# A change to a kernel

A Trainium2 kernel in Tile. Each change is traced through the code before it is run; then its result is given, and at the end why.

## The inputs

From the reference program:

~~~python
kernel_name = 'mk_prb_d2_jaxref_r8_587b2d'
~~~

The reference program's inputs, by name, type and shape:

~~~text
L0_attn_query: float32 [4, 1024, 128]
L0_attn_key: float32 [4, 256, 128]
L0_attn_value: float32 [4, 256, 128]
L0_attn_in_proj_weight: float32 [384, 128]
L0_attn_out_proj_weight: float32 [128, 128]
L0_ffn_w_gate: float32 [352, 128]
L0_ffn_w_up: float32 [352, 128]
L0_ffn_w_down: float32 [128, 352]
L1_attn_Wq: float32 [128, 128]
L1_attn_Wk: float32 [128, 128]
L1_attn_Wv: float32 [128, 128]
L1_attn_Wo: float32 [128, 128]
L1_attn_bo: float32 [128]
L1_attn_Wconv: float32 [128, 128, 3]
L1_ffn_gate_w: float32 [128, 8]
L1_ffn_bias: float32 [8]
L1_ffn_up_w: float32 [8, 128, 512]
L1_ffn_up_b: float32 [8, 512]
L1_ffn_down_w: float32 [8, 512, 128]
L1_ffn_down_b: float32 [8, 128]
L1_ffn_sw_up: float32 [128, 512]
L1_ffn_sb_up: float32 [512]
L1_ffn_sw_down: float32 [512, 128]
L1_ffn_sb_down: float32 [128]
~~~

## The kernel

This version passes the check below. Parts that the changes do not touch are left out, as marked.

~~~python
from contextlib import ExitStack
import concourse.bass as bass
import concourse.tile as tile
from concourse import mybir
from concourse._compat import with_exitstack
from concourse.masks import make_identity
F32 = mybir.dt.float32
I32 = mybir.dt.int32
BF = mybir.dt.bfloat16
AF = mybir.ActivationFunctionType
# ... lines 11 to 16 stand in the diff
class Stream:
    def __init__(self, gen, total):
        self.gen, self.total, self.done, self.live = gen, total, 0.0, True
    def step(self):
        try:
            self.done += next(self.gen) or 0.0
        except StopIteration:
            self.live = False
def weave(*streams):
    streams = [s for s in streams if s is not None]
    while True:
        live = [s for s in streams if s.live]
        if not live:
            return
        min(live, key=lambda s: s.done / s.total).step()
@with_exitstack
def block_kernel(ctx: ExitStack, tc: tile.TileContext, a: dict, out: bass.AP):
    nc = tc.nc
    x_in = a["L0_attn_query"]
    B, T, E = x_in.shape
    H = 16
    D = E // H
    G = 4
    NT = T // P
# ... lines 41 to 58 stand in the diff
    count = [0]
    def mk(pool, shape, dtype, tag):
        count[0] += 1
        return pool.tile(shape, dtype, tag=tag, name=f"{tag}_{count[0]}")
    def const(shape, dtype, tag):
        return mk(cp, shape, dtype, tag)
    def big():
        return mk(p_big, [P, 2, 512], F32, "big")
    def misc():
        return mk(p_misc, [P, 512], F32, "misc")
    ident = const([P, P], F32, "ident")
    make_identity(nc, ident)
    identb = const([P, P], BF, "identb")
    nc.vector.tensor_copy(identb, ident)
    def mask(tag, width, base, step, cm):
        m = const([P, width], BF, tag)
        nc.gpsimd.memset(m, 0.0)
        nc.gpsimd.affine_select(
            out=m, in_=m, pattern=[[step, width]], compare_op=ALU.is_ge,
            fill=NEG, base=base, channel_multiplier=cm,
        )
        return m
    m0_q = mask("m0_q", P, 0, -1, 1)
    m1_q = [mask(f"m1_q{r}", 48, r, -3, 1) for r in range(3)]
    eps_c = const([P, NT, 1], F32, "eps_c")
# ... lines 84 to 91 stand in the diff
    VW = D + 1
    vaugs = []
    for layer, nkt in ((0, NT), (1, -(-TK1 // P))):
        pair = []
        for i in range(2):
            v = const([P, nkt, H * VW + 32], F32, f"vaug{layer}{i}")
            nc.vector.memset(v, 0.0)
            nc.vector.memset(
                v[:, :, : H * VW].rearrange("p j (h r) -> p j h r", r=VW)[:, :, :, D : D + 1], 1.0
            )
            pair.append(v)
        vaugs.append(pair)
    NSQ, NSK = 4, 3
    sqs, sks = [], []
    for i in range(NSQ):
        t_ = const([P, G, 512], BF, f"sq{i}")
        nc.vector.memset(t_, 0.0)
        sqs.append(t_)
    for i in range(NSK):
        t_ = const([P, G, T], BF, f"sk{i}")
        nc.vector.memset(t_, 0.0)
        nc.vector.memset(t_[96:99], 1.0)
        sks.append(t_)
    def load_x(b):
        x = const([P, NT, E], F32, f"x{b}")
        nc.sync.dma_start(out=x, in_=x_in[b].rearrange("(t p) e -> p t e", p=P))
        return x
    xs = [load_x(b) for b in range(B)]
    nat_in = mk(ring, [P, 3, E], F32, "ring")
    nc.sync.dma_start(out=nat_in, in_=a["L0_attn_in_proj_weight"].rearrange("(s p) e -> p s e", p=P))
    nat_wg = mk(ring, [P, 3, E], F32, "ring")
    nat_wu = mk(ring, [P, 3, E], F32, "ring")
    for nat, src in ((nat_wg, a["L0_ffn_w_gate"]), (nat_wu, a["L0_ffn_w_up"])):
        nc.sync.dma_start(out=nat[:, 0:2, :], in_=src[0:256, :].rearrange("(s p) e -> p s e", p=P))
# ... lines 126 to 153 stand in the diff
        return ps[:cols, :rows]
    def plain_w(tag, src):
        w = const([P, E], F32, tag)
        nc.vector.tensor_copy(w, transposed(src, P, P))
        return w
    def quant(dst, src, npart, nb):
        sc = mk(w2, [P, nb], F32, "qsc")[:npart]
        rs = mk(w2, [P, nb], F32, "qrs")[:npart]
        m = mk(w1, [P, nb, 16], F32, "qm")[:npart]
        mi = m.bitcast(I32)
        nc.vector.tensor_reduce(sc, src, axis=AX.X, op=ALU.max, apply_absolute_value=True)
        nc.vector.tensor_scalar(sc, sc, 1.0 / 6.0, 1e-12, ALU.mult, ALU.max)
        nc.vector.reciprocal(rs, sc)
        nc.vector.tensor_scalar(rs, rs, 1.0 - 2.0**-22, None, ALU.mult)
        nc.vector.tensor_tensor(dst, src, rs.unsqueeze(2).to_broadcast([npart, nb, 16]), ALU.mult)
        nc.vector.tensor_scalar(
            mi, dst.bitcast(I32), 0x7F800000, 0x00400000, ALU.bitwise_and, ALU.bitwise_or
        )
        nc.vector.tensor_scalar(m, m, 1.5, None, ALU.max)
        nc.vector.scalar_tensor_tensor(dst, dst, 2.0**-22, m, ALU.mult, ALU.add)
        nc.vector.tensor_tensor(dst, dst, m, ALU.subtract)
        nc.vector.scalar_tensor_tensor(
            dst, dst, 2.0**22, sc.unsqueeze(2).to_broadcast([npart, nb, 16]), ALU.mult, ALU.mult
        )
    def blocks(ap):
        return ap.rearrange("p (n k) -> p n k", k=16)
# ... lines 180 to 182 left out
    wgu = [const([P, INTER], F32, "wg"), const([P, INTER], F32, "wu")]
    for w, nat in zip(wgu, (nat_wg, nat_wu)):
        r = INTER - 256
        full = blocks(nat[:, 0:2, :].rearrange("p s e -> p (s e)"))
        quant(full, full, P, 16)
        quant(blocks(nat[:r, 2, :]), blocks(nat[:r, 2, :]), r, 8)
        for s, (i0, n) in enumerate(ICH):
            nc.scalar.copy(w[:, i0 : i0 + n], transposed(nat[:n, s, :], n, P))
    wd = const([P, len(ICH), E], F32, "wd")
    quant(blocks(nat_wd), blocks(nat_wd), P, INTER // 16)
    for s, (i0, n) in enumerate(ICH):
        nc.scalar.copy(wd[:n, s, :], transposed(nat_wd[:, i0 : i0 + n], P, n))
    def load_nat(name):
        nat = mk(ring, [P, E], F32, "ring")
# ... lines 197 to 201 left out
    wv1 = plain_w("wv1", load_nat("L1_attn_Wv"))
    wo1 = plain_w("wo1", load_nat("L1_attn_Wo"))
    nat_conv = mk(ring, [P, E, 3], F32, "ring")
    nc.sync.dma_start(out=nat_conv, in_=a["L1_attn_Wconv"])
# ... lines 206 to 222 stand in the diff
            nc.vector.bn_aggr(mv[:, t, :], st[:, t, :])
        nc.gpsimd.tensor_tensor(rstd, mv[:, :, 1:2], eps_c, ALU.add)
        nc.gpsimd.tensor_tensor(rstd, rstd, mhalf, ALU.pow)
        for t in range(NT):
            nc.vector.tensor_scalar(
                xn[:, t, :], x[:, t, :], mv[:, t, 0:1], rstd[:, t, :], ALU.subtract, ALU.mult
            )
        return xn
    def transpose_tokens(dst, src):
        for q in range(NT // 4):
            ps = misc()
            for t in range(4):
# ... lines 235 to 248 stand in the diff
            self.tk = TK1 if layer else T
            self.vis = Causal1() if layer else Causal0()
            self.vaug = vaugs[layer][b % 2]
            self.sk = {}
            self.ons = None
        def project(self, wq, wk, wv, srcq, srck):
# ... lines 255 to 279 stand in the diff
                for s_, (j, kp) in enumerate(kts):
                    nc.tensor.matmul(
                        ps[:kp, s_ * P : (s_ + 1) * P], srck[:, j * P : j * P + kp], wv,
                        start=True, stop=True,
                    )
                for kp in (P, kts[-1][1]) if kts[-1][1] < P else (P,):
                    some = [(s_, j) for s_, (j, n) in enumerate(kts) if n == kp]
                    s0, j1, n = some[0][0], some[0][1], len(some)
                    nc.vector.tensor_copy(
                        self.vaug[:kp, j1 : j1 + n, : H * VW].rearrange(
                            "p j (h r) -> p j h r", r=VW
                        )[:, :, :, 0:D],
                        ps[:kp, s0 * P : (s0 + n) * P].rearrange("p (j h d) -> p j h d", h=H, d=D),
                    )
                yield 1
    class Causal0:
        def by_query(self, i):
            return (i + 1) * P, i * P, m0_q
        def by_key(self, c):
            for j in range(4 * c + 4):
                q0 = max(c * 512, j * P)
                yield j, P, q0, P if j >= 4 * c else 0, 0, -1
    class Causal1:
# ... lines 303 to 306 left out
        def by_key(self, c):
            for j in range(-(-TK1 // P)):
                kp = min(P, TK1 - j * P)
                q0, q1 = max(c * 512, 3 * P * j), (c + 1) * 512
                if q0 >= q1:
                    continue
# ... lines 313 to 315 left out
    class Unit:
        def __init__(self, ph, g, c):
            self.ph, self.g, self.c = ph, g, c
        def load(self):
            ph, g, c = self.ph, self.g, self.c
# ... lines 321 to 344 left out
        def maxima(self):
            sq, sk, c = self.sq, self.sk, self.c
            neg = mk(w2, [P, G, 4], F32, "neg")
            for t in range(4):
                kc, k0, m = self.ph.vis.by_query(4 * c + t)
                nh = 4 if kc <= 256 else 2 if kc <= 512 else 1
                for h0 in range(0, G, nh):
# ... lines 352 to 358 left out
                    for hh in range(nh):
                        h = h0 + hh
                        lhs = sq[:96, h, t * P : (t + 1) * P]
                        for n0 in range(0, kc, 512):
                            n1 = min(n0 + 512, kc)
# ... lines 364 to 370 left out
                    nc.vector.tensor_reduce(
                        neg[:, h0 : h0 + nh, t : t + 1], pv_[:, :, :kc],
                        axis=AX.X, op=ALU.max, negate=True,
# ... lines 374 to 377 left out
            flat = neg.rearrange("p h t -> p (h t)")
# ... lines 379 to 391 left out
        def weighted(self):
            ph, g, c, sq, sk = self.ph, self.g, self.c, self.sq, self.sk
            pv = mk(p_pv, [P, 512], F32, "pv")
            keys = list(ph.vis.by_key(c))
            def front(key):
                j, kp, q0, w, base, cm = key
# ... lines 398 to 400 left out
                for h0 in range(0, G, nh):
# ... lines 402 to 405 left out
                    for hh in range(nh):
                        nc.tensor.matmul(
                            ps[:kp, hh, :n], sk[:, h0 + hh, j * P : j * P + kp],
                            sq[:, h0 + hh, q0 - c * 512 : 512], start=True, stop=True,
                        )
                    nc.scalar.activation(pr[:kp, :, :n], ps[:kp, :, :n], AF.Exp, scale=SCALE)
                    if w:
                        nc.gpsimd.affine_select(
                            out=pr[:kp, :, :w], in_=pr[:kp, :, :w], pattern=[[0, nh], [1, w]],
                            compare_op=ALU.is_ge, fill=0.0, base=base, channel_multiplier=cm,
                        )
                    out_ += [pr[:, hh, :] for hh in range(nh)]
                    yield nh * n
                queue.append((key, out_))
            def back(key, prs):
                j, kp, q0, w, base, cm = key
                n = (c + 1) * 512 - q0
                for h in range(G):
                    h9 = (g * G + h) * VW
                    nc.tensor.matmul(
                        pv[32 * h : 32 * h + 32, q0 - c * 512 : 512],
                        ph.vaug[:kp, j, h9 : h9 + 32], prs[h][:kp, :n],
# ... lines 428 to 430 left out
            for key in keys:
                yield from front(key)
                if len(queue) > 1:
                    back(*queue.pop(0))
            while queue:
                back(*queue.pop(0))
# ... lines 437 to 443 stand in the diff
                    ps[:, t * P : (t + 1) * P], osb[:, t * P : (t + 1) * P], ident
                )
            v = ps.rearrange("p (t h r) -> p t h r", r=32, h=G)
            rs = mk(w2, [P, 4, G, 1], F32, "rsum")
            nc.vector.reciprocal(rs, v[:, :, :, D : D + 1])
            nc.vector.tensor_tensor(
                ph.ons[:, 4 * c : 4 * c + 4, 4 * g : 4 * g + 4, :],
                v[:, :, :, 0:D], rs.to_broadcast([P, 4, G, D]), ALU.mult,
            )
            yield 0
            if g == G - 1:
                self.finish()
        def finish(self):
            ph, c = self.ph, self.c
            wo = wo1 if ph.layer else wo0
            x = xs[ph.b]
            ps = misc()
            for t in range(4):
                nc.tensor.transpose(
                    ps[:, t * P : (t + 1) * P],
                    ph.ons[:, 4 * c + t, :, :].rearrange("p h d -> p (h d)"), ident,
                )
            oT = mk(w2, [P, 512], F32, "osb")
            nc.scalar.copy(oT, ps)
            ps = misc()
            for t in range(4):
                nc.tensor.matmul(
                    ps[:, t * P : (t + 1) * P], oT[:, t * P : (t + 1) * P], wo, start=True, stop=True
                )
# ... lines 473 to 506 stand in the diff
            yield 1
            for t in (tp, tp + 1):
                ps = misc()
                hq = mk(w2, [P, len(ICH), P], F32, "hq")
                for s, (i0, n) in enumerate(ICH):
                    nc.tensor.transpose(ps[:n, s * P : (s + 1) * P], hh[:, t % 2, i0 : i0 + n], ident)
                full = INTER // P
                nc.scalar.copy(hq[:, :full, :], ps[:, : full * P].rearrange("p (s q) -> p s q", q=P))
                n = ICH[-1][1]
                nc.scalar.copy(hq[:n, full, :], ps[:n, full * P : (full + 1) * P])
                ps = misc()
                for s, (i0, n) in enumerate(ICH):
                    nc.tensor.matmul(
                        ps[:, :E], hq[:n, s, :], wd[:n, s, :], start=s == 0, stop=s == len(ICH) - 1
# ... lines 521 to 536 stand in the diff
        x3 = xnT[:, : 3 * n].rearrange("p (n r) -> p n r", r=3)
        for r in range(3):
            nc.tensor.matmul(ps[:, :n], wconv[:, r, :], x3[:, :, r], start=r == 0, stop=r == 2)
        nc.vector.tensor_copy(kt[:, 0:1], xnT[:, 0:1])
# ... lines 541 to 645 stand in the diff
    order = [ph0[0], ph0[1], ph1[0], ph0[2], ph1[1], ph0[3], ph1[2], ph1[3]]
    units = [Unit(ph, g, c) for ph in order for g in range(G) for c in range(NC)]
    N, LEAD, U = len(units), 2, G * NC
    where = {id(ph): i * U for i, ph in enumerate(order)}
# ... lines 650 to 673 stand in the diff
            best = None
            for s in main:
                if s.live and (best is None or s.done / s.total < best[0]):
                    best = (s.done / s.total, s)
            for n0, n1, s in side:
                if s.live:
                    f = s.done / s.total * (n1 - n0 + 1) - (n - n0)
                    if (f < 1.0 or n >= n1) and (best is None or f < best[0]):
                        best = (f, s)
# ... lines 683 to 692 stand in the diff
    import concourse.bacc as _bacc
    import concourse.tile as _tile
    from concourse import mybir as _mybir
    from concourse.bass_utils import run_bass_kernel_spmd as _run
    nc = _bacc.Bacc("TRN2", target_bir_lowering=False, num_devices=1)
    arrays, args = {}, {}
# ... lines 699 to 709 stand in the diff
        block_kernel(tc, args, out)
    r = _run(nc, [arrays], core_ids=[0])
    return r.results[0]["out_0_dram"]
~~~

## The check

Each version is built for the chip and then run in the instruction-level simulator with its race detector on. The run must end, and the outputs must be finite and agree with the reference within bounds. A version can fail by a data race, a semaphore race, a deadlock, NaN or inf, wrong values, a read of memory that it has not written, or a refusal by the build. The simulator fills memory that was never written with NaN and refuses most reads of bytes that still belong to an earlier tile. Tile gives a tile its slot at its first write; tiles of one tag take their slots in the order in which the code first writes them, while other ready work may be reordered; a deadlock over slots is found when the kernel is built.

## Change 1, to the kernel above

~~~diff
--- before.py
+++ after.py
@@ -11,6 +11,7 @@
 ALU = mybir.AluOpType
 AX = mybir.AxisListType
 PSUM = bass.MemoryType.PSUM
+AFTER = mybir.DependencyInfo(mybir.DependencyClass.Sync, mybir.DependencyReason.DATA)
 P = 128
 NEG = -1e30
 EPS = 1e-5
@@ -41,18 +42,26 @@
     NC = T // 512
     INTER = a["L0_ffn_w_gate"].shape[0]
     TK1 = (T - 3) // 3 + 2
-    NE = a["L1_ffn_up_w"].shape[0]
-    IE = a["L1_ffn_up_w"].shape[2]
+    NE = a["L1_ffn_gate_w"].shape[1]
+    IE = a["L1_ffn_sw_up"].shape[1]
     NI = IE // P
     ICH = [(i, min(P, INTER - i)) for i in range(0, INTER, P)]
     SCALE = float(D) ** -0.5
+    WROW = a["wall"].shape[1]
+    GROUPS = [(0, 1), (2, 3)]
+    ntiles = lambda nb: (2 * T * nb + NE * (P - 1)) // P
+    MAXT = max(ntiles(len(g_)) for g_ in GROUPS)
     cp = ctx.enter_context(tc.tile_pool(name="const", bufs=1))
     w1 = ctx.enter_context(tc.tile_pool(name="w1", bufs=1))
     w2 = ctx.enter_context(tc.tile_pool(name="w2", bufs=2))
     ring = ctx.enter_context(tc.tile_pool(name="ring", bufs=4))
-    wst = ctx.enter_context(tc.tile_pool(name="wst", bufs=B))
-    dram = ctx.enter_context(tc.tile_pool(name="dram", bufs=2, space=bass.MemoryType.DRAM))
-    dramw = ctx.enter_context(tc.tile_pool(name="dramw", bufs=B, space=bass.MemoryType.DRAM))
+    xk = ctx.enter_context(tc.tile_pool(name="xk", bufs=2))
+    spl = ctx.enter_context(tc.tile_pool(name="spl", bufs=6))
+    gp = ctx.enter_context(tc.tile_pool(name="gp", bufs=1))
+    wring = ctx.enter_context(tc.tile_pool(name="wring", bufs=5))
+    hring = ctx.enter_context(tc.tile_pool(name="hring", bufs=4))
+    dram = ctx.enter_context(tc.tile_pool(name="dram", bufs=3, space=bass.MemoryType.DRAM))
+    dram1 = ctx.enter_context(tc.tile_pool(name="dram1", bufs=1, space=bass.MemoryType.DRAM))
     p_big = ctx.enter_context(tc.tile_pool(name="p_big", bufs=3, space=PSUM))
     p_misc = ctx.enter_context(tc.tile_pool(name="p_misc", bufs=1, space=PSUM))
     p_pv = ctx.enter_context(tc.tile_pool(name="p_pv", bufs=1, space=PSUM))
@@ -84,8 +93,19 @@
     nc.gpsimd.memset(eps_c, EPS)
     mhalf = const([P, NT, 1], F32, "mhalf")
     nc.gpsimd.memset(mhalf, -0.5)
-    ones_row = const([1, P], F32, "ones_row")
-    nc.gpsimd.memset(ones_row, 1.0)
+    ones_b = const([P, P], BF, "ones_b")
+    nc.vector.memset(ones_b, 1.0)
+    below = const([P, P], BF, "below")
+    nc.gpsimd.affine_select(
+        out=below, in_=ones_b, pattern=[[1, P]], compare_op=ALU.is_gt,
+        fill=0.0, base=0, channel_multiplier=-1,
+    )
+    zrow = const([P, 1, P], F32, "zrow")
+    nc.vector.memset(zrow, 0.0)
+    iota_p = const([P, 1], F32, "iota_p")
+    nc.gpsimd.iota(iota_p, [[0, 1]], base=0, channel_multiplier=1, allow_small_or_imprecise_dtypes=True)
+    iota_j = const([P, MAXT], F32, "iota_j")
+    nc.gpsimd.iota(iota_j, [[1, MAXT]], base=0, channel_multiplier=0, allow_small_or_imprecise_dtypes=True)
     rev = const([P, NT, NE], F32, "rev")
     for e in range(NE):
         nc.gpsimd.memset(rev[:, :, e : e + 1], float(NE - e))
@@ -126,28 +146,18 @@
         nc.sync.dma_start(out=nat[: INTER - 256, 2, :], in_=src[256:INTER, :])
     nat_wd = mk(ring, [P, INTER], F32, "ring")
     nc.sync.dma_start(out=nat_wd, in_=a["L0_ffn_w_down"])
-    upw = const([P, NE + 1, IE], F32, "upw")
-    downw = const([P, NE + 1, NI, E], F32, "downw")
-    nc.gpsimd.dma_start(out=upw[:, NE, :], in_=a["L1_ffn_sw_up"])
-    nc.gpsimd.dma_start(out=downw[:, NE, :, :], in_=a["L1_ffn_sw_down"].rearrange("(c p) h -> p c h", p=P))
-    for e in range(0, NE, 4):
-        nc.gpsimd.dma_start(
-            out=upw[:, e : e + 4, :], in_=a["L1_ffn_up_w"][e : e + 4].rearrange("e h i -> h e i")
-        )
-    for e in range(0, NE, 4):
-        nc.gpsimd.dma_start(
-            out=downw[:, e : e + 4, :, :].rearrange("p e c h -> p (e c) h"),
-            in_=a["L1_ffn_down_w"][e : e + 4].rearrange("e (c p) h -> p (e c) h", p=P),
-        )
+    s_up = const([P, IE], F32, "s_up")
+    s_down = const([P, NI, E], F32, "s_down")
+    nc.gpsimd.dma_start(out=s_up, in_=a["L1_ffn_sw_up"])
+    nc.gpsimd.dma_start(out=s_down, in_=a["L1_ffn_sw_down"].rearrange("(c p) h -> p c h", p=P))
     gate_w = const([P, NE], F32, "gate_w")
     nc.sync.dma_start(out=gate_w, in_=a["L1_ffn_gate_w"])
-    gate_b = const([1, NE], F32, "gate_b")
-    nc.sync.dma_start(out=gate_b, in_=a["L1_ffn_bias"].unsqueeze(0))
+    gate_b = const([NE, 1], F32, "gate_b")
+    nc.sync.dma_start(out=gate_b, in_=a["L1_ffn_bias"].unsqueeze(1))
     bo_bc = const([P, E], F32, "bo_bc")
     nc.sync.dma_start(out=bo_bc, in_=a["L1_attn_bo"].unsqueeze(0).to_broadcast([P, E]))
-    db9 = const([NE + 1, E], F32, "db9")
-    nc.sync.dma_start(out=db9[0:NE, :], in_=a["L1_ffn_down_b"])
-    nc.sync.dma_start(out=db9[NE : NE + 1, :], in_=a["L1_ffn_sb_down"].unsqueeze(0))
+    sb_bc = const([P, E], F32, "sb_bc")
+    nc.sync.dma_start(out=sb_bc, in_=a["L1_ffn_sb_down"].unsqueeze(0).to_broadcast([P, E]))
     def transposed(src, rows, cols):
         ps = misc()
         nc.tensor.transpose(ps[:cols, :rows], src, ident[:rows, :rows])
@@ -206,17 +216,15 @@
     wconv = const([P, 3, E], F32, "wconv")
     for r in range(3):
         nc.vector.tensor_copy(wconv[:, r, :], transposed(nat_conv[:, :, r], P, P))
-    NB = (NE + 1) * NI
-    nat_ub = mk(ring, [NB, P], F32, "ring")
-    nc.sync.dma_start(out=nat_ub[0 : NE * NI, :], in_=a["L1_ffn_up_b"].rearrange("e (c p) -> (e c) p", p=P))
-    nc.sync.dma_start(out=nat_ub[NE * NI : NB, :], in_=a["L1_ffn_sb_up"].rearrange("(c p) -> c p", p=P))
-    upb = const([P, NB], F32, "upb")
-    nc.vector.tensor_copy(upb, transposed(nat_ub, NB, P))
-    def layernorm(x):
+    nat_ub = mk(ring, [NI, P], F32, "ring")
+    nc.sync.dma_start(out=nat_ub, in_=a["L1_ffn_sb_up"].rearrange("(c p) -> c p", p=P))
+    s_ub = const([P, NI], F32, "s_ub")
+    nc.vector.tensor_copy(s_ub, transposed(nat_ub, NI, P))
+    def layernorm(x, pool, tag):
         st = mk(w1, [P, NT, 6], F32, "lnst")
         mv = mk(w1, [P, NT, 2], F32, "lnmv")
         rstd = mk(w1, [P, NT, 1], F32, "lnrs")
-        xn = mk(w2, [P, NT, E], F32, "xn")
+        xn = mk(pool, [P, NT, E], F32, tag)
         for t in range(NT):
             nc.vector.bn_stats(st[:, t, :], x[:, t, :])
         for t in range(NT):
@@ -235,14 +243,15 @@
                 nc.tensor.transpose(ps[:, t * P : (t + 1) * P], src[:, 4 * q + t, :], ident)
             nc.scalar.copy(dst[:, q * 512 : (q + 1) * 512], ps)
             yield 1
-    def split3(ps, n, tag):
-        s = mk(w1, [P, 3, T], BF, tag)
-        r = mk(w1, [P, T], F32, "resid")
-        nc.scalar.copy(s[:, 0, :n], ps)
-        nc.vector.tensor_tensor(r[:, :n], ps, s[:, 0, :n], ALU.subtract)
-        nc.scalar.copy(s[:, 1, :n], r[:, :n])
-        nc.vector.tensor_tensor(s[:, 2, :n], r[:, :n], s[:, 1, :n], ALU.subtract)
-        return s
+    def split3(ps, n, dst, parts):
+        r = mk(w1, [P, 512], F32, "resid")[:, :n]
+        sp = [mk(spl, [P, 512], BF, "spl")[:, :n] for _ in range(3)]
+        nc.scalar.copy(sp[0], ps)
+        nc.vector.tensor_tensor(r, ps, sp[0], ALU.subtract)
+        nc.scalar.copy(sp[1], r)
+        nc.vector.tensor_tensor(sp[2], r, sp[1], ALU.subtract)
+        for i in range(parts):
+            nc.sync.dma_start(out=dst(i), in_=sp[i % 3])
     class Phase:
         def __init__(self, layer, b):
             self.layer, self.b = layer, b
@@ -255,25 +264,15 @@
             tk = self.tk
             self.drq = mk(dram, [H, 3, D, T], BF, "drq")
             self.drk = mk(dram, [H, 5, D, T], BF, "drk")
-            ps = big()
-            for c in range(NC):
-                nc.tensor.matmul(
-                    ps[:, c, :], wq, srcq[:, c * 512 : (c + 1) * 512], start=True, stop=True
-                )
-            s = split3(ps.rearrange("p c n -> p (c n)"), T, "qsplit")
-            for i in range(3):
-                nc.sync.dma_start(out=self.drq[:, i], in_=s[:, i, :])
-            yield 1
-            ps = big()
-            for c0 in range(0, tk, 512):
-                n = min(512, tk - c0)
-                nc.tensor.matmul(
-                    ps[:, c0 // 512, :n], wk, srck[:, c0 : c0 + n], start=True, stop=True
-                )
-            s = split3(ps.rearrange("p c n -> p (c n)")[:, :tk], tk, "ksplit")
-            for i in range(5):
-                nc.sync.dma_start(out=self.drk[:, i, :, :tk], in_=s[:, i % 3, :tk])
-            yield 1
+            for w, src, n_all, dr, parts in (
+                (wq, srcq, T, self.drq, 3), (wk, srck, tk, self.drk, 5)
+            ):
+                for c0 in range(0, n_all, 512):
+                    n = min(512, n_all - c0)
+                    ps = misc()
+                    nc.tensor.matmul(ps[:, :n], w, src[:, c0 : c0 + n], start=True, stop=True)
+                    split3(ps[:, :n], n, lambda i: dr[:, i, :, c0 : c0 + n], parts)
+                    yield 1
             for j0 in range(0, tk, 512):
                 ps = misc()
                 kts = [(j, min(P, tk - j * P)) for j in range(j0 // P, min(j0 // P + 4, -(-tk // P)))]
@@ -437,7 +436,7 @@
             osb = mk(w2, [P, 512], F32, "osb")
             nc.scalar.copy(osb, pv)
             if ph.ons is None:
-                ph.ons = mk(w2, [P, NT, H, D], F32, "on")
+                ph.ons = mk(w1, [P, NT, H, D], F32, "on")
             ps = misc()
             for t in range(4):
                 nc.tensor.transpose(
@@ -473,34 +472,33 @@
             xc = x[:, 4 * c : 4 * c + 4, :].rearrange("p t e -> p (t e)")
             nc.vector.tensor_tensor(xc, xc, ps, ALU.add)
     def before0(ph, state):
-        xn = layernorm(xs[ph.b])
+        xn = layernorm(xs[ph.b], w2, "xn")
         state["xn"] = xn
         yield 1
-        xnT = mk(w2, [P, T], F32, "xnT")
+        xnT = mk(w1, [P, T], F32, "xnT")
         yield from transpose_tokens(xnT, xn)
         yield from ph.project(wq0, wk0, wv0, xnT, xnT)
     def ffn0(b, state):
         x, xn = xs[b], state["xn"]
-        xq = mk(w1, [P, NT, E], F32, "xq")
         flat = blocks(xn.rearrange("p t e -> p (t e)"))
-        quant(blocks(xq.rearrange("p t e -> p (t e)")), flat, P, T // 16)
+        for i in range(2):
+            half = flat[:, i * T // 32 : (i + 1) * T // 32, :]
+            quant(half, half, P, T // 32)
         yield 1
-        xqT = mk(w2, [P, T], F32, "xnT")
-        yield from transpose_tokens(xqT, xq)
+        xqT = mk(w1, [P, T], F32, "xqT")
+        yield from transpose_tokens(xqT, xn)
         for tp in range(0, NT, 2):
-            hh = mk(w2, [P, 2, INTER], F32, "hh")
+            hh = mk(w1, [P, 2, INTER], F32, "hh")
             for t in (tp, tp + 1):
                 ps = big()
                 for s in range(2):
                     nc.tensor.matmul(
                         ps[:, s, :INTER], xqT[:, t * P : (t + 1) * P], wgu[s], start=True, stop=True
                     )
-                sg = mk(w2, [P, INTER], F32, "sg")
-                nc.scalar.activation(sg, ps[:, 0, :INTER], AF.Tanh, scale=0.5)
-                nc.vector.scalar_tensor_tensor(sg, sg, 1.0, ps[:, 0, :INTER], ALU.add, ALU.mult)
-                nc.vector.scalar_tensor_tensor(
-                    hh[:, t % 2, :], sg, 0.5, ps[:, 1, :INTER], ALU.mult, ALU.mult
-                )
+                h = hh[:, t % 2, :]
+                nc.scalar.activation(h, ps[:, 0, :INTER], AF.Tanh, scale=0.5)
+                nc.vector.scalar_tensor_tensor(h, h, 1.0, ps[:, 0, :INTER], ALU.add, ALU.mult)
+                nc.vector.scalar_tensor_tensor(h, h, 0.5, ps[:, 1, :INTER], ALU.mult, ALU.mult)
                 yield 1
             hb = blocks(hh.rearrange("p t i -> p (t i)"))
             quant(hb, hb, P, 2 * INTER // 16)
@@ -521,16 +519,15 @@
                     )
                 nc.vector.tensor_tensor(x[:, t, :], x[:, t, :], ps[:, :E], ALU.add)
                 yield 1
-    def before1(ph, state):
+    def before1(ph, state, grp):
         x = xs[ph.b]
-        xn = layernorm(x)
+        xn = layernorm(x, xk, "xn2")
+        state["xn2"] = xn
         nc.gpsimd.tensor_tensor(x, x, bo_bc.unsqueeze(1).to_broadcast([P, NT, E]), ALU.add)
         yield 1
-        xnT = mk(w2, [P, T], F32, "xnT")
+        xnT = mk(w1, [P, T], F32, "xn2T")
         yield from transpose_tokens(xnT, xn)
         state["xn2T"] = xnT
-        state["xd"] = mk(dramw, [P, T], F32, "xd")
-        nc.sync.dma_start(out=state["xd"], in_=xnT)
         kt = mk(w1, [P, TK1], F32, "ktmp")
         ps = misc()
         n = TK1 - 1
@@ -541,105 +538,248 @@
         nc.vector.tensor_copy(kt[:, 1:TK1], ps[:, :n])
         yield 1
         yield from ph.project(wq1, wk1, wv1, xnT, kt)
-        yield from routing(state)
-    def routing(state):
+        yield from grp.route(ph.b, xnT)
+    class Group:
+        def __init__(self, batches):
+            self.batches = batches
+            self.nt = nt = NT * len(batches)
+            self.tiles = ntiles(len(batches))
+            self.o = mk(gp, [P, 2, nt, NE], F32, "g_o")
+            self.w = mk(gp, [P, 2, nt, 1], F32, "g_w")
+            self.m = mk(gp, [P, nt + 1, NE], BF, "g_m")
+            nc.gpsimd.memset(self.m[:, nt, :], 0.0)
+            self.xs = mk(dram1, [self.tiles * P, E], F32, f"xs{batches[0]}")
+            self.ys = mk(dram1, [self.tiles * P, E], F32, f"ys{batches[0]}")
+            self.cleared = nc.gpsimd.dma_start(
+                out=self.xs.rearrange("(t p) e -> p t e", p=P),
+                in_=zrow.to_broadcast([P, self.tiles, E]),
+            )
+        def route(self, b, xnT):
+            t0 = NT * self.batches.index(b)
+            ps = misc()
+            for c in range(NC):
+                pg = big()[:NE, 0, :]
+                nc.tensor.matmul(
+                    pg, gate_w, xnT[:, c * 512 : (c + 1) * 512], start=True, stop=True
+                )
+                sT = mk(w1, [P, 512], F32, "resid")[:NE]
+                nc.scalar.activation(sT, pg, AF.Sigmoid, bias=gate_b)
+                for t in range(4):
+                    nc.tensor.transpose(
+                        ps[:, (4 * c + t) * NE : (4 * c + t + 1) * NE],
+                        sT[:, t * P : (t + 1) * P], ident[:NE, :NE],
+                    )
+            shape = [P, NT, NE]
+            s = mk(w1, shape, F32, "rt_s")
+            nc.vector.tensor_copy(s, ps[:, : NT * NE].rearrange("p (t e) -> p t e", e=NE))
+            yield 1
+            m1, m2 = (self.w[:, k, t0 : t0 + NT, :] for k in range(2))
+            o1, o2 = (self.o[:, k, t0 : t0 + NT, :] for k in range(2))
+            top = mk(w1, [P, NT, 1], F32, "rt_top")
+            s2 = mk(w1, shape, F32, "rt_s2")
+            def first_largest(dst, m, v):
+                nc.vector.tensor_reduce(m, v, axis=AX.X, op=ALU.max)
+                nc.vector.tensor_tensor(dst, v, m.to_broadcast(shape), ALU.is_equal)
+                nc.vector.tensor_tensor(dst, dst, rev, ALU.mult)
+                nc.vector.tensor_reduce(top, dst, axis=AX.X, op=ALU.max)
+                nc.vector.tensor_tensor(dst, dst, top.to_broadcast(shape), ALU.is_equal)
+            first_largest(o1, m1, s)
+            nc.vector.scalar_tensor_tensor(s2, o1, -4.0, s, ALU.mult, ALU.add)
+            first_largest(o2, m2, s2)
+            nc.vector.tensor_tensor(self.m[:, t0 : t0 + NT, :], o1, o2, ALU.add)
+            nc.vector.scalar_tensor_tensor(top, m1, 1e-6, m2, ALU.add, ALU.add)
+            nc.vector.reciprocal(top, top)
+            nc.vector.tensor_tensor(m1, m1, top, ALU.mult)
+            nc.vector.tensor_tensor(m2, m2, top, ALU.mult)
+            yield 1
+        def plan(self):
+            nt, nj = self.nt, self.tiles
+            ps = misc()[:, : (nt + 1) * NE].rearrange("p (t e) -> p t e", e=NE)
+            nc.tensor.matmul(ps, below, self.m, start=True, stop=False)
+            for t in range(nt):
+                nc.tensor.matmul(
+                    ps[:, t + 1 :, :], ones_b,
+                    self.m[:, t : t + 1, :].to_broadcast([P, nt - t, NE]),
+                    start=False, stop=t == nt - 1,
+                )
+            yield 1
+            ni = mk(w1, [P, NE], I32, "pl_ni")
+            nf = mk(w1, [P, NE], F32, "pl_nf")
+            en = mk(w1, [P, 1, NE], F32, "pl_en")
+            nc.vector.tensor_scalar(ni, ps[:, nt, :], float(P - 1), None, ALU.add)
+            nc.vector.tensor_scalar(ni, ni, 7, None, ALU.arith_shift_right)
+            nc.vector.tensor_copy(nf, ni)
+            nc.vector.tensor_copy(en[:, :, 0], nf[:, 0:1])
+            for e in range(1, NE):
+                nc.vector.tensor_tensor(en[:, :, e], en[:, :, e - 1], nf[:, e : e + 1], ALU.add)
+            st = mk(w1, [P, 1, NE], F32, "pl_st")
+            nc.vector.tensor_tensor(st[:, 0, :], en[:, 0, :], nf, ALU.subtract)
+            slot = mk(w1, [P, nt, NE], F32, "pl_slot")
+            nc.vector.scalar_tensor_tensor(
+                slot, st.to_broadcast([P, nt, NE]), float(P), ps[:, :nt, :], ALU.mult, ALU.add
+            )
+            self.rows = mk(gp, [P, 2, nt], I32, "g_rows")
+            row = mk(w1, [P, nt, 1], F32, "pl_row")
+            for k in range(2):
+                nc.vector.tensor_tensor(self.o[:, k], self.o[:, k], slot, ALU.mult)
+                nc.vector.tensor_reduce(row, self.o[:, k], axis=AX.X, op=ALU.add)
+                nc.vector.tensor_copy(self.rows[:, k, :], row[:, :, 0])
+            cmp = mk(w1, [P, MAXT, NE], F32, "ktmp")[:, :nj]
+            ex = mk(w1, [P, MAXT, 1], F32, "pl_ex")[:, :nj]
+            nc.vector.tensor_tensor(
+                cmp, iota_j[:, :nj].unsqueeze(2).to_broadcast([P, nj, NE]),
+                en.to_broadcast([P, nj, NE]), ALU.is_ge,
+            )
+            nc.vector.tensor_reduce(ex, cmp, axis=AX.X, op=ALU.add)
+            nc.vector.tensor_scalar(ex, ex, float(NE - 1), float(P), ALU.min, ALU.mult)
+            self.wrows = mk(gp, [P, MAXT], I32, "g_wrows")
+            nc.vector.tensor_scalar(self.wrows[:, :nj], ex[:, :, 0], iota_p, None, ALU.add)
+            yield 1
+        def scatter(self, states):
+            key = f"scatter{self.batches[0]}"
+            moves = []
+            for bi, b in enumerate(self.batches):
+                xn = states[b]["xn2"]
+                for t in range(NT):
+                    for k in range(2):
+                        i = bi * NT + t
+                        m = nc.gpsimd.indirect_dma_start(
+                            out=self.xs,
+                            out_offset=bass.IndirectOffsetOnAxis(
+                                ap=self.rows[:, k, i : i + 1], axis=0
+                            ),
+                            in_=xn[:, t, :], in_offset=None,
+                        )
+                        tc.declare_no_dep(m.ins, group=key, reason="distinct rows")
+                        tc.add_to_no_dep_group(key, m.ins)
+                        tc.add_manual_dep(m.ins, self.cleared.ins.name, AFTER, reason="cleared first")
+                        moves.append(m)
+                    if t % 4 == 3:
+                        yield 1
+            done = nc.gpsimd.memset(mk(gp, [P, 1], F32, "g_done"), 0.0)
+            for m in moves:
+                tc.add_manual_dep(done.ins, m.ins.name, AFTER, reason="all rows are there")
+            tc.declare_fence(done.ins, group=key)
+            self.scattered = done
+        def experts(self):
+            for j0 in range(0, self.tiles, 4):
+                nj = min(4, self.tiles - j0)
+                xg = mk(w2, [P, 4, E], F32, "xg")
+                ld = nc.sync.dma_start(
+                    out=xg[:, :nj, :],
+                    in_=self.xs[j0 * P : (j0 + nj) * P].rearrange("(t p) e -> p t e", p=P),
+                )
+                tc.add_manual_dep(ld.ins, self.scattered.ins.name, AFTER, reason="all rows are there")
+                ws = []
+                for j in range(j0, j0 + nj):
+                    w = mk(wring, [P, WROW], F32, "wexp")
+                    nc.gpsimd.indirect_dma_start(
+                        out=w, out_offset=None, in_=a["wall"],
+                        in_offset=bass.IndirectOffsetOnAxis(ap=self.wrows[:, j : j + 1], axis=0),
+                    )
+                    ws.append(w)
+                ps = misc()
+                for t in range(nj):
+                    nc.tensor.transpose(ps[:, t * P : (t + 1) * P], xg[:, t, :], ident)
+                xT = mk(w2, [P, 4, P], F32, "xgT")
+                nc.vector.tensor_copy(
+                    xT[:, :nj, :], ps[:, : nj * P].rearrange("p (t n) -> p t n", n=P)
+                )
+                yield 1
+                hs = []
+                for t0 in range(0, nj, 2):
+                    pu = big()
+                    for t in range(t0, min(t0 + 2, nj)):
+                        for c in range(NI):
+                            nc.tensor.matmul(
+                                pu[:, t - t0, c * P : (c + 1) * P],
+                                ws[t][:, c * P : (c + 1) * P], xT[:, t, :], start=True, stop=True,
+                            )
+                        h = mk(hring, [P, NI, P], F32, "hact")
+                        for c in range(NI):
+                            nc.scalar.activation(
+                                h[:, c, :], pu[:, t - t0, c * P : (c + 1) * P], AF.Gelu,
+                                bias=ws[t][:, 2 * IE + c : 2 * IE + c + 1],
+                            )
+                        hs.append(h)
+                ps = misc()
+                y = mk(w2, [P, 4, E], F32, "xg")
+                for t in range(nj):
+                    for c in range(NI):
+                        nc.tensor.matmul(
+                            ps[:, t * P : (t + 1) * P], hs[t][:, c, :],
+                            ws[t][:, IE + c * P : IE + (c + 1) * P],
+                            start=c == 0, stop=c == NI - 1,
+                        )
+                    nc.vector.tensor_tensor(
+                        y[:, t, :], ps[:, t * P : (t + 1) * P], ws[t][:, 2 * IE + NI :], ALU.add
+                    )
+                nc.sync.dma_start(
+                    out=self.ys[j0 * P : (j0 + nj) * P].rearrange("(t p) e -> p t e", p=P),
+                    in_=y[:, :nj, :],
+                )
+                yield 1
+        def combine(self, b, state):
+            x = xs[b]
+            acc = mk(w1, [P, NT, E], F32, "acc")
+            nc.sync.dma_start(out=acc, in_=state["acc"])
+            bi = self.batches.index(b)
+            for t in range(NT):
+                for k in range(2):
+                    yk = mk(w2, [P, E], F32, "yk")
+                    i = bi * NT + t
+                    nc.gpsimd.indirect_dma_start(
+                        out=yk, out_offset=None, in_=self.ys,
+                        in_offset=bass.IndirectOffsetOnAxis(ap=self.rows[:, k, i : i + 1], axis=0),
+                    )
+                    nc.vector.scalar_tensor_tensor(
+                        acc[:, t, :], yk, self.w[:, k, i, :], acc[:, t, :], ALU.mult, ALU.add
+                    )
+                if t % 2 == 1:
+                    yield 1
+            mx = mk(w1, [P, NT, 1], F32, "mx")
+            nc.vector.tensor_reduce(mx, acc, axis=AX.X, op=ALU.max, apply_absolute_value=True)
+            nc.vector.tensor_scalar(mx, mx, 0.1, 1e-6, ALU.mult, ALU.add)
+            nc.vector.reciprocal(mx, mx)
+            nc.vector.tensor_scalar(mx, mx, 0.1, None, ALU.mult)
+            for t in range(NT):
+                nc.vector.scalar_tensor_tensor(
+                    acc[:, t, :], acc[:, t, :], mx[:, t, :], x[:, t, :], ALU.mult, ALU.add
+                )
+            nc.sync.dma_start(out=out[b].rearrange("(t p) e -> p t e", p=P), in_=acc)
+            yield 1
+    def shared(state):
         xnT = state["xn2T"]
-        ps = misc()
-        for t in range(NT):
-            dst = ps[:, t * NE : (t + 1) * NE]
-            nc.tensor.matmul(dst, xnT[:, t * P : (t + 1) * P], gate_w, start=True, stop=False)
-            nc.tensor.matmul(dst, ones_row, gate_b, start=False, stop=True)
-        shape = [P, NT, NE]
-        s = mk(w1, shape, F32, "rt_s")
-        nc.scalar.activation(s, ps[:, : NT * NE].rearrange("p (t e) -> p t e", e=NE), AF.Sigmoid)
-        m1 = mk(w1, [P, NT, 1], F32, "rt_m1")
-        m2 = mk(w1, [P, NT, 1], F32, "rt_m2")
-        top = mk(w1, [P, NT, 1], F32, "rt_top")
-        o1 = mk(w1, shape, F32, "rt_o1")
-        o2 = mk(w1, shape, F32, "rt_o2")
-        s2 = mk(w1, shape, F32, "rt_s2")
-        def first_largest(dst, m, v):
-            nc.vector.tensor_reduce(m, v, axis=AX.X, op=ALU.max)
-            nc.vector.tensor_tensor(dst, v, m.to_broadcast(shape), ALU.is_equal)
-            nc.vector.tensor_tensor(dst, dst, rev, ALU.mult)
-            nc.vector.tensor_reduce(top, dst, axis=AX.X, op=ALU.max)
-            nc.vector.tensor_tensor(dst, dst, top.to_broadcast(shape), ALU.is_equal)
-        first_largest(o1, m1, s)
-        nc.vector.scalar_tensor_tensor(s2, o1, -4.0, s, ALU.mult, ALU.add)
-        first_largest(o2, m2, s2)
-        nc.vector.tensor_tensor(o1, o1, o2, ALU.add)
-        nc.vector.tensor_tensor(o1, o1, s, ALU.mult)
-        nc.vector.scalar_tensor_tensor(m1, m1, 1e-6, m2, ALU.add, ALU.add)
-        nc.vector.reciprocal(m1, m1)
-        w9 = mk(wst, [P, NT, NE + 1], F32, "w9")
-        nc.gpsimd.memset(w9[:, :, NE : NE + 1], 1.0)
-        nc.vector.tensor_tensor(w9[:, :, 0:NE], o1, m1.to_broadcast(shape), ALU.mult)
-        ps = big()
-        for t in range(NT):
-            nc.tensor.transpose(
-                ps[: NE + 1, t // 4, (t % 4) * P : (t % 4 + 1) * P], w9[:, t, :], ident
+        state["acc"] = mk(dram, [P, NT, E], F32, "acc")
+        for c2 in range(NC):
+            hs = []
+            for i0 in range(0, NI, 2):
+                ps = big()
+                for i in range(2):
+                    nc.tensor.matmul(
+                        ps[:, i, :], s_up[:, (i0 + i) * P : (i0 + i + 1) * P],
+                        xnT[:, c2 * 512 : (c2 + 1) * 512], start=True, stop=True,
+                    )
+                for i in range(2):
+                    h = mk(hring, [P, NI, P], F32, "hact").rearrange("p c n -> p (c n)")
+                    nc.scalar.activation(
+                        h, ps[:, i, :], AF.Gelu, bias=s_ub[:, i0 + i : i0 + i + 1]
+                    )
+                    hs.append(h)
+            ps = misc()
+            for t in range(4):
+                for i in range(NI):
+                    nc.tensor.matmul(
+                        ps[:, t * P : (t + 1) * P], hs[i][:, t * P : (t + 1) * P],
+                        s_down[:, i, :], start=i == 0, stop=i == NI - 1,
+                    )
+            acc = mk(w2, [P, 4, E], F32, "xg")
+            nc.vector.tensor_tensor(
+                acc, ps.rearrange("p (t e) -> p t e", e=E),
+                sb_bc.unsqueeze(1).to_broadcast([P, 4, E]), ALU.add,
             )
-        w9T = mk(w1, [P, T], F32, "resid")[: NE + 1]
-        nc.vector.tensor_copy(w9T, ps[: NE + 1].rearrange("p c n -> p (c n)"))
-        drw = mk(dramw, [NE + 1, T], F32, "drw")
-        nc.sync.dma_start(out=drw, in_=w9T)
-        state["w9"], state["w9T"] = w9, drw
-        yield 1
-    def experts(b, state):
-        x, w9 = xs[b], state["w9"]
-        xnT = mk(w2, [P, T], F32, "xnT")
-        nc.sync.dma_start(out=xnT, in_=state["xd"])
-        w9T = mk(w1, [P, T], F32, "resid")[: NE + 1]
-        nc.sync.dma_start(out=w9T, in_=state["w9T"])
-        acc = mk(w2, [P, NT, E], F32, "xn")
-        for e in [NE, *range(NE)]:
-            hs = []
-            for ic in range(NI):
-                ps = big()
-                for c in range(NC):
-                    nc.tensor.matmul(
-                        ps[:, c, :], upw[:, e, ic * P : (ic + 1) * P],
-                        xnT[:, c * 512 : (c + 1) * 512], start=True, stop=True,
-                    )
-                h = mk(ring, [P, T], F32, "ring")
-                col = e * NI + ic
-                nc.scalar.activation(
-                    h, ps.rearrange("p c n -> p (c n)"), AF.Gelu, bias=upb[:, col : col + 1]
-                )
-                hs.append(h)
-                yield 1
-            ps = big()
-            po = ps.rearrange("p c (t e) -> p (c t) e", e=E)
-            for t in range(NT):
-                for ic in range(NI):
-                    nc.tensor.matmul(
-                        po[:, t, :], hs[ic][:, t * P : (t + 1) * P], downw[:, e, ic, :],
-                        start=ic == 0, stop=ic == NI - 1 and e < NE,
-                    )
-                if e == NE:
-                    nc.tensor.matmul(
-                        po[:, t, :], w9T[:, t * P : (t + 1) * P], db9, start=False, stop=True
-                    )
-                if t % 4 == 3:
-                    yield 1
-            if e == NE:
-                nc.vector.tensor_copy(acc, po)
-            else:
-                for t in range(NT):
-                    nc.vector.scalar_tensor_tensor(
-                        acc[:, t, :], po[:, t, :], w9[:, t, e : e + 1], acc[:, t, :], ALU.mult, ALU.add
-                    )
+            nc.sync.dma_start(out=state["acc"][:, 4 * c2 : 4 * c2 + 4, :], in_=acc)
             yield 1
-        mx = mk(w1, [P, NT, 1], F32, "mx")
-        nc.vector.tensor_reduce(mx, acc, axis=AX.X, op=ALU.max, apply_absolute_value=True)
-        nc.vector.tensor_scalar(mx, mx, 0.1, 1e-6, ALU.mult, ALU.add)
-        nc.vector.reciprocal(mx, mx)
-        nc.vector.tensor_scalar(mx, mx, 0.1, None, ALU.mult)
-        for t in range(NT):
-            nc.vector.scalar_tensor_tensor(
-                acc[:, t, :], acc[:, t, :], mx[:, t, :], x[:, t, :], ALU.mult, ALU.add
-            )
-        nc.sync.dma_start(out=out[b].rearrange("(t p) e -> p t e", p=P), in_=acc)
     st0, st1 = [{} for _ in range(B)], [{} for _ in range(B)]
     ph0 = [Phase(0, b) for b in range(B)]
     ph1 = [Phase(1, b) for b in range(B)]
@@ -650,24 +790,51 @@
     fillers = []
     def filler(n0, n1, gen, total):
         fillers.append((n0, n1, Stream(gen, float(total))))
+    groups = []
     for b in range(1, B):
         w = where[id(ph0[b])]
-        filler(max(0, w - 7), w - 2, before0(ph0[b], st0[b]), 7)
+        filler(max(0, w - 7), w - 2, before0(ph0[b], st0[b]), 9)
     for b in range(B):
         w = where[id(ph0[b])]
         filler(w, w + 7, ffn0(b, st0[b]), 23)
-        w = where[id(ph1[b])]
-        filler(w - 6 if b < 3 else w - 6, w - 2, before1(ph1[b], st1[b]), 10)
+    def group_of(b):
+        for g_ in groups:
+            if b in g_.batches:
+                return g_
+        groups.append(Group(next(bs for bs in GROUPS if b in bs)))
+        return groups[-1]
+    def block1(b):
+        yield from before1(ph1[b], st1[b], group_of(b))
+        yield from shared(st1[b])
+    def plan(bs):
+        grp = group_of(bs[0])
+        yield from grp.plan()
+        yield from grp.scatter(st1)
+    def experts(bs):
+        yield from group_of(bs[0]).experts()
+    def combine(b):
+        yield from group_of(b).combine(b, st1[b])
+    for b in range(B):
+        w0 = where[id(ph0[b])] + 10
+        filler(w0, min(where[id(ph1[b])] - 2, w0 + 5), block1(b), 12)
+    filler(25, 26, plan((0, 1)), 6)
+    filler(27, 45, experts((0, 1)), 20)
+    filler(43, 46, combine(0), 5)
+    filler(46, 48, combine(1), 5)
+    filler(55, 55, plan((2, 3)), 6)
+    filler(56, 65, experts((2, 3)), 20)
+    filler(66, 66, combine(2), 5)
+    filler(67, 67, combine(3), 5)
     for _ in before0(ph0[0], st0[0]):
         pass
     units[0].load()
-    for n in range(N + LEAD):
+    for n in range(N + LEAD + 2):
         if n + 1 < N:
             units[n + 1].load()
         main = []
         if n < N:
             main.append(Stream(units[n].maxima(), units[n].max_total()))
-        if n >= LEAD:
+        if LEAD <= n < N + LEAD:
             main.append(Stream(units[n - LEAD].weighted(), units[n - LEAD].exp_total()))
         side = [f for f in fillers if f[0] <= n and f[2].live]
         while True:
@@ -683,10 +850,10 @@
             if best is None:
                 break
             best[1].step()
-    for b in range(B):
-        for _ in experts(b, st1[b]):
-            pass
+    for n0, n1, s in fillers:
+        assert not s.live and s.done == s.total, (n0, n1, s.done, s.total)
 _UNUSED = ("L0_attn_key", "L0_attn_value")
+_STACKED = ("L1_ffn_up_w", "L1_ffn_down_w", "L1_ffn_up_b", "L1_ffn_down_b")
 _OUT = ((4, 1024, 128), "float32")
 def kernel(**inputs):
     import numpy as _np
@@ -699,11 +866,28 @@
     for name, v in inputs.items():
         if name in _UNUSED:
             continue
+        if name in _STACKED:
+            continue
         v = _np.ascontiguousarray(v)
         arrays[f"in_{name}_dram"] = v
         args[name] = nc.dram_tensor(
             f"in_{name}_dram", v.shape, _mybir.dt.from_np(v.dtype), kind="ExternalInput"
         ).ap()
+    uw, dw, ub, db = (_np.asarray(inputs[n]) for n in _STACKED)
+    ne, h, i = uw.shape
+    wall = _np.concatenate(
+        [
+            uw.reshape(ne, h, 128, i // 128).transpose(0, 1, 3, 2).reshape(ne * 128, i),
+            dw.reshape(ne * 128, i // 128 * h),
+            ub.reshape(ne * 128, i // 128),
+            _np.repeat(db, 128, axis=0),
+        ],
+        axis=1,
+    )
+    arrays["in_wall_dram"] = wall
+    args["wall"] = nc.dram_tensor(
+        "in_wall_dram", wall.shape, _mybir.dt.from_np(wall.dtype), kind="ExternalInput"
+    ).ap()
     shape, dtype = _OUT
     out = nc.dram_tensor("out_0_dram", shape, _mybir.dt.from_np(_np.dtype(dtype)), kind="ExternalOutput").ap()
     with _tile.TileContext(nc) as tc:
~~~

### Trace

1. The diff in order.
 - Header: AFTER, NE/IE from other inputs, WROW, GROUPS, MAXT, new pools (xk 2, spl 6, gp 1, wring 5, hring 4, dram1 1), and dram from 2 to 3.
 - Constants: ones_b, below, zrow, iota_p, iota_j. Expert weights leave SBUF; s_up, s_down, s_ub, sb_bc and gate_b [NE,1] enter.
 - layernorm takes a pool; split3 works on 512 columns; project uses misc.
 - ffn0 quantises xn in place and reuses hh.
 - Group: route, plan, scatter, experts, combine. shared is new.
 - Filler windows, two more rounds, an assert, and the wall array.

2. Sizes. x is [4,1024,128], so NT=8, NC=2. In shared, `h` is NI*128 wide and receives `ps[:, i, :]` of 512, so NI=4 and IE=512. The loads by fours and the name db9 suggest NE=8. A pair of batches gives (4096+8*127)//128 = 39 tiles, so MAXT=39.

3. Do the assert's totals hold? before0: 1+2+(2+2+2)=9. block1 with TK1=342: 1+2+1+(2+1+1)+2+2=12. plan: 2+4=6. experts: ten trips by two yields, 20. combine: 4+1=5. ffn0: 1+2+4*5=23. All match, and the last round n=67 runs the filler at 67.

4. Does wall match its use? up is reshaped so that chunk c, column p is hidden index 4p+c; dw's row p holds 4p+c in chunk c; ub likewise. db is repeated over 128 rows and added per token. Width 512+512+4+128=1156 agrees with the slices `2 * IE + c` and `2 * IE + NI :`.

5. Is the rank arithmetic right? `below` keeps j-p>0, so the first matmul counts smaller partitions. It opens with start=True over all 17*8=136 columns; trip t adds tile t's count to `ps[:, t + 1 :, :]`, of nt-t tiles, which is the broadcast's count; trip 15 reaches only row 16. One start in the bank, so no later clearing. Counts to 4096 are exact in fp32. en is the exclusive end, and the is_ge count names the expert, clamped to 7. Closed.

6. PSUM: big 3*2 banks, misc 1, pv 1, total 8. plan yields with its misc tile live; later misc users wait, while its readers `ni` and `slot` need only w1 tiles free by then. No cycle there.

7. Could gp's single slots deadlock? Group (2,3) is made at n=34. g_w is still read by combine(0) and combine(1) until n=48, but route(2) writes the new g_w in rounds 34 to 39. That write waits for those combines. They need experts((0,1)), state["acc"] and rows, none of them made by route(2). route(3), at 50 to 54, may hold misc while rt_s is busy, but comes after combine(1). With other ready work allowed past the blocked write, no cycle follows. g_rows and g_wrows are rewritten at 55, after their readers.

8. Other rings. xn2 has two slots: b=0,1 scatter by 26, b=2 begins at 34. hact takes four at a time with no yield between filling and use. wexp: four held, five slots, one user. w1 "on" is finished before the next phase's first weighted result. The in-place quant of xn runs after before0's transposes were written. These close on their readers.

9. Scatter: zeroing is ordered by `add_manual_dep(m.ins, self.cleared.ins.name, ...)`; moves are unordered among themselves but hit distinct rows, since slot is a unique rank. The load waits on `self.scattered`, which waits on every move. Unused rows are zero, hence finite.

10. Is ys written before combine gathers it? Windows: `filler(27, 45, experts((0, 1)), 20)` and `filler(43, 46, combine(0), 5)`. They overlap. The pacing is `f = s.done / s.total * (n1 - n0 + 1) - (n - n0)`, stepping while f<1. For experts in round 42: 0.95*done-15<1 holds at 16 (0.2) and fails at 17 (1.15). So round 43 opens with done=17.

11. Yield 17 is the first yield of trip j0=32: the weights are gathered and xT copied, but the store `out=self.ys[j0 * P : ...]` for tiles 32..35 is still to be emitted. Only tiles 0..31 are stored in code order. At n=43 experts has f=17*0.95-16=0.15 while combine(0) has f=0, so combine is stepped first. It emits four gathers, t=0,1 and k=0,1, from self.ys. Dependencies follow code order, so the later store is ordered after the gathers, not before.

12. Do those gathers name rows of tile 32 or above? Ranks run in token order, so batch 0's t=0,1 have the lowest ranks of each expert: with even loads about 64 rows at the start of expert 7's region. That region starts at the sum of seven rounded-up counts, about 28 plus 3.5 for padding, near 31.5. If it starts at 31 or lower with those rows in its first tile, all named rows are stored; if at 32 or later, the gather reads rows of ys that nothing has written. The routing data decides.

13. The remaining steps: combine's second step in round 43 follows experts' step to 18 (f 0.15 against 0.8), so tiles to 35 are stored; t=2,3 then lie in or near expert 7's first tile. Rounds 44 and 45 read batch 0's later ranks, about two tiles into expert 7, mostly below 36. combine(1) starts at 46, after experts ends, and group (2,3) is strictly sequential at 65 and 66. Only combine(0)'s opening is exposed.

14. Weighing: no line ties combine(0) to the end of experts; safety rests on expert 7's first tile being below 32, about an even chance. A failing gather meets never-written ys rows, holding NaN. No certain fault was found elsewhere. The forecast leans slightly to that unwritten read; a pass would rest on the actual expert counts.

Verdict before the run: it reads memory that it has not written, or goes out of bounds (chance of passing: 45 in 100).

### Result

The version produced NaN or inf.

~~~text
NonfiniteError: ys0_598_2513 has 896 nan elements, 5.46875% of the runs that the gather moves
~~~

## Trying a fix

Steps 10 to 12 found it: the 896 NaN elements are 7 rows of 128, 5.46875% of the 16384 elements that one gather from `ys0` moves. The repair must emit every store before `combine(0)`; ending the experts' window at 42 does so without overlapping the combines further.

~~~diff
--- before.py
+++ after.py
@@ -819,5 +819,5 @@
         filler(w0, min(where[id(ph1[b])] - 2, w0 + 5), block1(b), 12)
     filler(25, 26, plan((0, 1)), 6)
-    filler(27, 45, experts((0, 1)), 20)
+    filler(27, 42, experts((0, 1)), 20)
     filler(43, 46, combine(0), 5)
     filler(46, 48, combine(1), 5)
~~~

At n=42 the condition `n >= n1` lets experts run to its end, so all 39 tiles of ys are stored in code order before combine(0) opens at 43. Pool sizes and step totals stay. The new risk is a different interleaving with block1(2), whose write of g_w waits for the combines; experts needs nothing from that write. A numerical fault in the later group could still show, but its windows are sequential. A pass is likely. Chance of passing: 82 in 100.

The patched version passed the check.

The run confirms that the build finds no deadlock with the shorter window and that the simulator meets no unwritten row; the patched version was not run on a chip. The patch cures the fault: experts now ends in round 42, before `combine(0)` opens. It gives up their overlap and the experts' spread over rounds 43 to 45. The safety still rests on window numbers, since no line ties the gathers to the generator's end.

## Why change 1 failed

The deciding rule comes from the code and from Tile's tracking in code order: a gather can depend only on stores already issued, whatever rows its indices name. Before the change, one `experts` generator accumulated in SBUF and finished its batch itself, so no reader of the experts' sums could be paced ahead of their writer. On a chip those seven rows would be whatever DRAM held, so the output is harmed too; not run.

The trace in hindsight. The forecast named the true fault, which the check reported as NaN; steps 10 and 11 decided it. Step 12's open doubt is settled in the main: some gathered rows did lie past the stored tiles, though the message does not say that they belong to t=0 or 1.

Step 13 is false in "Only combine(0)'s opening is exposed". In round 44 the gathers of t=4 and 5 still run with only tiles 0..35 stored, and no line bounds their rows below 36; t=2 and 3 likewise. Its "Rounds 44 and 45 read batch 0's later ranks ... mostly below 36" misses that round 45 steps experts first (0.05 against 0.4), so all 39 tiles are stored there. Step 14's "safety rests on expert 7's first tile being below 32" is too narrow for the same reason. The patched version removes the exposure of all these gathers at once.

Step 2 inferred NE=8; the loads by fours and the assert's 20 steps of experts, which held in the patched run, leave no other value.

To carry over. Where interleaved generators share a buffer, check that each store stands in code order before every read that may need it; where the windows of writer and reader overlap, step the pacing formula by hand. A gather whose indices are known only at run time may need any of the stores.
